# Two gated cross-attention layers with low-rank and ternary feed-forward blocks

A Trainium2 kernel in raw Bass, and a series of changes to it. Each change is traced through the code, then its result is given.

The kernel runs in phases: `load_phase` loads and transposes the inputs, `attention_phase` runs for each layer over eight groups of four heads, and `low_rank_phase` and `ternary_phase` compute the feed-forward parts. Most operands of the large products are split into a high float32r part made by the Scalar engine and a low remainder made by the Vector or Pool engine. A `Norm` passes each of eight 128-token tiles through `vector_stats`, `pool_rstd`, `vector_apply`, `tensor_transpose`, `scalar_high` and `vector_low`. In attention every engine walks the same `STEPS`, with the middle groups in a `Fori` loop. Inside a phase the order between engines comes from semaphores that count completed instructions, and `wait_count` turns a group and an index into the count to wait for.

## The inputs

The reference program's inputs, by name, type and shape:

~~~text
x: float32 [16, 64, 512]
ctx_4096: float32 [16, 64, 512]
pos_BxS2: int32 [16, 64]
mask_BxSxS2_ik0: int32 [16, 64, 64]
mask_BxSxS2_ff0: float32 [16, 64, 64]
g_xattn: float32 [2]
g_ffn: float32 [2]
L0_xattn_Wq: float32 [512, 4096]
L0_xattn_Wk: float32 [512, 1024]
L0_xattn_Wv: float32 [512, 1024]
L0_xattn_Wo: float32 [4096, 512]
L0_ffn_A: float32 [8, 16, 512]
L0_ffn_B: float32 [8, 512, 16]
L0_ffn_Wr: float32 [8, 512]
L0_ffn_br: float32 [8]
L1_xattn_wq: float32 [512, 4096]
L1_xattn_wk: float32 [512, 1024]
L1_xattn_wv: float32 [512, 1024]
L1_xattn_wo: float32 [4096, 512]
L1_ffn_gate_t: int32 [1792, 512]
L1_ffn_up_t: int32 [1792, 512]
L1_ffn_down_t: int32 [512, 1792]
L1_ffn_gate_s: float32 [1792]
L1_ffn_up_s: float32 [1792]
L1_ffn_down_s: float32 [512]
~~~

## The kernel

This version passes the check below. Parts that the changes do not touch are left out, as marked.

~~~python
from contextlib import ExitStack
import concourse.bass as bass
from concourse import mybir
P = 128
F32 = mybir.dt.float32
F32R = mybir.dt.float32r
I32 = mybir.dt.int32
U8 = mybir.dt.uint8
ALU = mybir.AluOpType
ACT = mybir.ActivationFunctionType
AX_X = mybir.AxisListType.X
BATCH, SEQ, DM = 16, 64, 512
TOK = BATCH * SEQ
NT = TOK // P
KC = DM // P
HALF = TOK // 2
D = 128
NG, HPG = 8, 4
SCALE = float(D) ** -0.5
MAX_POS = 512
EPS = 1e-5
FF = 1792
FFT = FF // P
NFP = FFT // 2
RH, RR = 8, 16
LAYERS = 2
PREFETCHED_LOW_RANK = 16 * (3 + RH)
PREFETCHED = PREFETCHED_LOW_RANK + 16 * 4
class Group:
    def __init__(self, added, register=None):
        self.added, self.register = added, register
    def __add__(self, n):
        return Group(self.added + n, self.register)
    def within(self, first, end):
        return self.register is not None or first <= self.added < end
    def number(self, per_group, c):
        c += self.added * per_group
        return c if self.register is None else self.register * per_group + c
    def count(self, per_group, c):
        assert self.register is None or (1 + self.added) * per_group + c > 0
        return self.number(per_group, c)
def wait_count(eng, sem, g, per_group, c):
    value = g.count(per_group, c)
    if not isinstance(value, int) or value > 0:
        eng.wait_ge(sem, value)
def back(g, t):
    return (g, t - 1) if t else (g + -1, NT - 1)
def ahead(g, t):
    return (g, t + 1) if t < NT - 1 else (g + 1, 0)
PROJ = {
    2: [("q", 0, 0)],
    3: [("q", 1, 0)],
    4: [("q", 2, 0), ("k", 0, 0)],
    5: [("q", 3, 0), ("v", 0, 0)],
    6: [("q", 0, 1), ("x", 0, 0)],
    7: [("q", 1, 1), ("v", 0, 1)],
    0: [("q", 2, 1), ("k", 0, 1)],
    1: [("q", 3, 1), ("x", 0, 1)],
}
STEPS = [2, 3, 4, 5, 6, 7, 0, 1]
UNITS = [u for t in STEPS for u in PROJ[t]]
ROPES = [u for u in UNITS if u[0] in "qk"]
NU, NR = len(UNITS), len(ROPES)
FIRST_HALF_ROPES = sum(u[2] == 0 for u in ROPES)
SPLIT_Q = {7: (2, 0), 0: (1, 1), 1: (1, 2), 2: (1, 3)}
PASSES = ((0, 0), (0, 1), (1, 0))
def proj_group(g, t):
    return g + 1 if t >= 2 else g
class Chip:
    def __init__(self, nc, ctx):
        self.nc, self.ctx = nc, ctx
    def sb(self, name, shape, dt=F32):
        return self.ctx.enter_context(self.nc.sbuf_tensor(name, shape, dt))
    def parts(self, name, shape):
        return [self.sb(f"{name}_{n}", shape, F32R) for n in ("hi", "lo")]
    def bank(self, name):
        return self.ctx.enter_context(self.nc.psum_tensor(name, [P, 512], F32))
def by_batch(ap):
    return ap.rearrange("p (b s) -> p b s", s=SEQ)
def by_chunk(ap):
    return ap.rearrange("p (c n) -> p c n", c=KC)
class Norm:
    def __init__(self, nc, sems, m, name, x_res, xn_parts, ring, banks, ident):
        self.nc, self.x_res, self.xn_parts, self.ring, self.banks, self.ident = nc, x_res, xn_parts, ring, banks, ident
        self.stats, self.mv = m.sb(name + "stats", [P, 2, 6]), m.sb(name + "mv", [P, NT, 2])
        self.var_eps, self.power, self.rstd = (m.sb(name + n, [P, NT]) for n in ("var_eps", "power", "rstd"))
        self.stats_done, self.aggr_done, self.eps_done, self.power_ready, self.rstd_ready, self.xn_ready, self.tr_done, self.hi, self.lo = (
            sems(name + n) for n in ("stats", "aggr", "eps", "power", "rstd", "xn", "tr", "hi", "lo"))
    def vector_stats(self, dve, t):
        self.nc.vector.bn_stats(self.stats[:, t % 2, :], self.x_res[:, t, :]).then_inc(self.stats_done, 1)
        dve.wait_ge(self.stats_done, t + 1)
        self.nc.vector.bn_aggr(self.mv[:, t, :], self.stats[:, t % 2, :]).then_inc(self.aggr_done, 1)
        dve.wait_ge(self.aggr_done, t + 1)
        self.nc.vector.tensor_scalar(self.var_eps[:, t:t + 1], self.mv[:, t, 1:2], EPS, None, ALU.add).then_inc(self.eps_done, 1)
    def pool_setup(self, pool):
        self.nc.gpsimd.memset(self.power[:], -0.5).then_inc(self.power_ready, 1)
        pool.wait_ge(self.power_ready, 1)
    def pool_rstd(self, pool, t):
        pool.wait_ge(self.eps_done, t + 1)
        self.nc.gpsimd.tensor_tensor(self.rstd[:, t:t + 1], self.var_eps[:, t:t + 1], self.power[:, t:t + 1], ALU.pow).then_inc(self.rstd_ready, 1)
    def vector_apply(self, dve, t):
        dve.wait_ge(self.rstd_ready, t + 1)
        if t >= 2:
            dve.wait_ge(self.tr_done, t - 1)
        self.nc.vector.tensor_scalar(self.ring[:, t % 2, :], self.x_res[:, t, :], self.mv[:, t, 0:1], self.rstd[:, t:t + 1],
                                     ALU.subtract, ALU.mult).then_inc(self.xn_ready, 1)
    def tensor_transpose(self, pe, t):
        n = len(self.banks)
        pe.wait_ge(self.xn_ready, t + 1)
        if t >= n:
            pe.wait_ge(self.lo, t - n + 1)
        for k in range(KC):
            last = self.nc.tensor.transpose(self.banks[t % n][:, k * P:(k + 1) * P], self.ring[:, t % 2, k * P:(k + 1) * P], self.ident[:])
        last.then_inc(self.tr_done, 1)
    def scalar_high(self, act, t):
        act.wait_ge(self.tr_done, t + 1)
        self.nc.scalar.activation(self.xn_parts[0][:, :, t * P:(t + 1) * P], by_chunk(self.banks[t % len(self.banks)][:]),
                                  ACT.Copy).then_inc(self.hi, 1)
    def vector_low(self, dve, t):
# ... lines 120 to 122 left out
class Weights:
    def __init__(self, nc, m, sem, arrays):
        self.nc, self.arrays = nc, arrays
        self.wq_raw, self.wq = m.sb("wq_raw", [P, 2, KC, D]), m.parts("wq", [P, HPG, KC, D])
        self.wk_raw, self.wk = m.sb("wk_raw", [P, KC, D]), m.parts("wk", [P, KC, D])
        self.wv_raw, self.wv = m.sb("wv_raw", [P, KC, D]), m.parts("wv", [P, KC, D])
        self.wo_raw, self.wo = m.sb("wo_raw", [P, HPG, DM]), m.parts("wo", [P, HPG, DM])
        self.wq_loaded = [sem(f"wq_loaded{i}") for i in range(2)]
        self.wk_loaded, self.wv_loaded, self.wo_loaded = (sem(n) for n in ("wk_loaded", "wv_loaded", "wo_loaded"))
        self.wq_hi, self.wq_lo, self.wk_hi, self.wk_lo, self.wv_hi, self.wv_lo, self.wo_hi, self.wo_lo_pool, self.wo_lo_dve = (
            sem(n) for n in ("wq_hi", "wq_lo", "wk_hi", "wk_lo", "wv_hi", "wv_lo", "wo_hi", "wo_lo_pool", "wo_lo_dve"))
    def source(self, which, g, layer):
        if g.register is None:
            layer = g.added // NG
        return self.arrays[layer][which], g + -NG * layer
    def load_wq(self, sp, g, h, layer):
        w, i = self.source(0, g, layer)
        wait_count(sp, self.wq_lo, g, HPG, h - 1)
        sp.dma_start(self.wq_raw[:, h % 2], w.rearrange("(c p) n -> p c n", p=P)[:, :, bass.ds(i.number(HPG * D, h * D), D)])\
          .then_inc(self.wq_loaded[h % 2], 16)
    def load_wk(self, sp, g, layer):
        w, i = self.source(1, g, layer)
        wait_count(sp, self.wk_lo, g, 1, 0)
        sp.dma_start(self.wk_raw[:], w.rearrange("(c p) n -> p c n", p=P)[:, :, bass.ds(i.number(D, 0), D)]).then_inc(self.wk_loaded, 16)
    def load_wv(self, sp, g, layer):
        w, i = self.source(2, g, layer)
        wait_count(sp, self.wv_lo, g, 1, 0)
        sp.dma_start(self.wv_raw[:], w.rearrange("(c p) n -> p c n", p=P)[:, :, bass.ds(i.number(D, 0), D)]).then_inc(self.wv_loaded, 16)
    def load_wo(self, sp, g, layer):
        w, i = self.source(3, g, layer)
        wait_count(sp, self.wo_lo_pool, g, 2, 0)
        wait_count(sp, self.wo_lo_dve, g, 2, 0)
        sp.dma_start(self.wo_raw[:], w[bass.ds(i.number(HPG * D, 0), HPG * D), :].rearrange("(h p) n -> p h n", p=P)).then_inc(self.wo_loaded, 16)
    def high_wq(self, act, g, h):
        wait_count(act, self.wq_loaded[h % 2], g, 32, 16 * (h // 2) + 16)
# ... lines 158 to 164 left out
    def high_wo(self, act, g):
        wait_count(act, self.wo_loaded, g, 16, 16)
        for h in (0, 2, 1, 3):
            self.nc.scalar.activation(self.wo[0][:, h], self.wo_raw[:, h], ACT.Copy).then_inc(self.wo_hi, 1)
    def low_wq(self, pool, g, h):
        wait_count(pool, self.wq_hi, g, HPG, h + 1)
        self.nc.gpsimd.tensor_tensor(self.wq[1][:, h], self.wq_raw[:, h % 2], self.wq[0][:, h].bitcast(F32), ALU.subtract).then_inc(self.wq_lo, 1)
    def low_wk(self, pool, g):
        wait_count(pool, self.wk_hi, g, 1, 1)
        self.nc.gpsimd.tensor_tensor(self.wk[1][:], self.wk_raw[:], self.wk[0][:].bitcast(F32), ALU.subtract).then_inc(self.wk_lo, 1)
    def low_wv(self, pool, g):
        wait_count(pool, self.wv_hi, g, 1, 1)
        self.nc.gpsimd.tensor_tensor(self.wv[1][:], self.wv_raw[:], self.wv[0][:].bitcast(F32), ALU.subtract).then_inc(self.wv_lo, 1)
    def low_wo_pool(self, pool, g):
        for i, h in enumerate((0, 1)):
            wait_count(pool, self.wo_hi, g, HPG, 2 * i + 1)
            self.nc.gpsimd.tensor_tensor(self.wo[1][:, h], self.wo_raw[:, h], self.wo[0][:, h].bitcast(F32), ALU.subtract).then_inc(self.wo_lo_pool, 1)
    def low_wo_vector(self, dve, g):
        for i, h in enumerate((2, 3)):
            wait_count(dve, self.wo_hi, g, HPG, 2 * i + 2)
            self.nc.vector.tensor_tensor(self.wo[1][:, h], self.wo_raw[:, h], self.wo[0][:, h].bitcast(F32), ALU.subtract).then_inc(self.wo_lo_dve, 1)
def load_phase(nc, sems, w, ctx_in, x_in, pos_in, tab_in, tab1_in, gx_in, gf_in, mask_in, x_res, ctx_parts, xn_parts, tables, rope1,
               x_mask, hidden, shown, gates, ident):
    with ExitStack() as c:
# ... lines 189 to 200 left out
        tr = [m.bank(f"ld_tr{i}") for i in range(3)]
        norm = Norm(nc, sems, m, "n0_", x_res, xn_parts, ring, [m.bank(f"ld_nt{i}") for i in range(3)], ident)
        tb = [m.bank(f"ld_tb{i}") for i in range(2)]
        x_loaded = [sems(f"ld_x{t}") for t in range(NT)]
# ... lines 205 to 208 left out
        tab_hi_ready, tab_lo_ready, pos_step, onehot_ready, tab_mm, tab_out, gate_done, mask_done = (
            sems("ld_" + n) for n in ("tab_hi", "tab_lo", "pos_step", "onehot", "tab_mm", "tab_out", "gates", "mask_done"))
        first = Group(0)
        block = c.enter_context(nc.Block())
        @block.sync
        def _(sp):
            for t in range(NT):
                sp.dma_start(x_res[:, t, :], x_in[t * P:(t + 1) * P, :]).then_inc(x_loaded[t], 16)
                if t == 1:
                    w.load_wq(sp, first, 0, 0)
                    w.load_wq(sp, first, 1, 0)
            w.load_wk(sp, first, 0)
            w.load_wv(sp, first, 0)
            w.load_wo(sp, first, 0)
            for half in range(2):
                sp.dma_start(x_mask[half * SEQ:(half + 1) * SEQ].bitcast(I32), mask_in.rearrange("b q k -> q b k")).then_inc(mask_loaded, 16)
            w.load_wq(sp, first, 2, 0)
            w.load_wq(sp, first, 3, 0)
            sp.dma_start(rope1[:], tab1_in).then_inc(rope_loaded, 16)
            sp.wait_ge(rope_loaded, 16)
        @block.scalar
        def _(act):
            def load_ctx(t):
                act.dma_start(ctx_nat[:, t % 4, :], ctx_in[t * P:(t + 1) * P, :]).then_inc(ctx_loaded[t], 16)
            for t in range(4):
                load_ctx(t)
                if t == 1:
                    act.dma_start(pos_i[:], pos_in).then_inc(pos_loaded, 16)
                    act.dma_start(tab[:], tab_in).then_inc(tab_loaded, 16)
            act.dma_start(gate_raw[:, 0:2], gx_in).then_inc(gate_loaded, 16)
            act.dma_start(gate_raw[:, 2:4], gf_in).then_inc(gate_loaded, 16)
            for t in range(NT + 2):
                if t < NT:
                    act.wait_ge(ctx_tr, t + 1)
                    nc.scalar.activation(ctx_parts[0][:, :, t * P:(t + 1) * P], by_chunk(tr[t % 3][:]), ACT.Copy).then_inc(ctx_hi, 1)
                    if t + 4 < NT:
                        load_ctx(t + 4)
                if t >= 2:
                    norm.scalar_high(act, t - 2)
                if t in (3, 4, 7, 8):
                    w.high_wq(act, first, (3, 4, 7, 8).index(t))
                if t == 5:
                    w.high_wk(act, first)
                if t == 6:
                    w.high_wv(act, first)
            w.high_wo(act, first)
            act.wait_ge(gate_loaded, 32)
            nc.scalar.activation(gates[:], gate_raw[:], ACT.Tanh).then_inc(gate_done, 1)
            for n in range(2):
                for h in range(2):
                    act.wait_ge(tab_mm, 2 * n + h + 1)
                    nc.scalar.activation(tables[:, n, h * HALF:(h + 1) * HALF], tb[h][:], ACT.Copy).then_inc(tab_out, 1)
        @block.gpsimd
        def _(pool):
            nc.gpsimd.memset(ident[:], 0.0).then_inc(ident_zero, 1)
            pool.wait_ge(ident_zero, 1)
            nc.gpsimd.affine_select(out=ident[:], in_=ident[:], compare_op=ALU.not_equal, fill=1.0, base=0,
                                    pattern=[[-1, P]], channel_multiplier=1).then_inc(ident_ready, 1)
            nc.gpsimd.iota(rowid_i[:], pattern=[[P, MAX_POS // P]], base=0, channel_multiplier=1).then_inc(rowid_ready, 1)
            norm.pool_setup(pool)
            for t in range(NT):
                norm.pool_rstd(pool, t)
                if t in (3, 4):
                    w.low_wq(pool, first, t - 3)
                if t == 5:
                    w.low_wk(pool, first)
                if t == 6:
                    w.low_wv(pool, first)
            w.low_wq(pool, first, 2)
            w.low_wq(pool, first, 3)
            w.low_wo_pool(pool, first)
        @block.vector
        def _(dve):
            def low_ctx(t):
                dve.wait_ge(ctx_hi, t + 1)
                nc.vector.tensor_tensor(ctx_parts[1][:, :, t * P:(t + 1) * P], by_chunk(tr[t % 3][:]),
                                        ctx_parts[0][:, :, t * P:(t + 1) * P].bitcast(F32), ALU.subtract).then_inc(ctx_lo, 1)
            for t in range(NT + 2):
                if t < NT:
                    dve.wait_ge(x_loaded[t], 16)
                    norm.vector_stats(dve, t)
                    low_ctx(t)
                if 1 <= t <= NT:
                    norm.vector_apply(dve, t - 1)
                if t == 3:
                    dve.wait_ge(tab_loaded, 16)
                    nc.vector.tensor_copy(tab_parts[0][:], tab[:]).then_inc(tab_hi_ready, 1)
                    dve.wait_ge(tab_hi_ready, 1)
                    nc.vector.tensor_tensor(tab_parts[1][:], tab[:], tab_parts[0][:].bitcast(F32), ALU.subtract).then_inc(tab_lo_ready, 1)
                    dve.wait_ge(rowid_ready, 1)
                    nc.vector.tensor_copy(rowid[:], rowid_i[:]).then_inc(pos_step, 1)
                    dve.wait_ge(pos_loaded, 16)
                    nc.vector.tensor_copy(posf[:], pos_i[:]).then_inc(pos_step, 1)
                    dve.wait_ge(pos_step, 2)
                    nc.vector.tensor_scalar(wrap, posf[:], 0.0, float(MAX_POS), ALU.is_lt, ALU.mult).then_inc(pos_step, 1)
                    dve.wait_ge(pos_step, 3)
                    nc.vector.tensor_tensor(posf[:], posf[:], wrap, ALU.add).then_inc(pos_step, 1)
                    dve.wait_ge(pos_step, 4)
                    nc.vector.tensor_scalar(wrap, posf[:], 0.0, float(MAX_POS - 1), ALU.max, ALU.min).then_inc(pos_step, 1)
                    dve.wait_ge(pos_step, 5)
                    for q in range(MAX_POS // P):
                        nc.vector.tensor_scalar(onehot[:, q, :], wrap, rowid[:, q:q + 1], None, ALU.is_equal).then_inc(onehot_ready, 1)
                if t >= 2:
                    norm.vector_low(dve, t - 2)
            w.low_wo_vector(dve, first)
            dve.wait_ge(mask_loaded, 32)
            nc.vector.tensor_scalar(hidden[:], x_mask[:].bitcast(I32), 0, None, ALU.is_equal).then_inc(mask_done, 1)
            nc.vector.tensor_scalar(shown[:], x_mask[:].bitcast(I32), 0, None, ALU.not_equal).then_inc(mask_done, 1)
        @block.tensor
        def _(pe):
            pe.wait_ge(ident_ready, 1)
            for t in range(NT + 1):
                if t < NT:
                    pe.wait_ge(ctx_loaded[t], 16)
                    if t >= 3:
                        pe.wait_ge(ctx_lo, t - 2)
                    for k in range(KC):
                        last = nc.tensor.transpose(tr[t % 3][:, k * P:(k + 1) * P], ctx_nat[:, t % 4, k * P:(k + 1) * P], ident[:])
                    last.then_inc(ctx_tr, 1)
                if t >= 1:
                    norm.tensor_transpose(pe, t - 1)
            pe.wait_ge(onehot_ready, MAX_POS // P)
            pe.wait_ge(tab_lo_ready, 1)
            for n in range(2):
                for h in range(2):
                    if n:
                        pe.wait_ge(tab_out, h + 1)
                    steps = [(q, part) for q in range(MAX_POS // P) for part in tab_parts]
                    for i, (q, part) in enumerate(steps):
                        last = nc.tensor.matmul(tb[h][:], part[:, q, n, :], onehot[:, q, h * HALF:(h + 1) * HALF],
                                                start=(i == 0), stop=(i == len(steps) - 1))
                    last.then_inc(tab_mm, 1)
class AttentionSignals:
    def __init__(self, sem):
        self.proj_done, self.s_done, self.t_done, self.pv_done, self.o_done = (
            sem(n) for n in ("proj_done", "s_done", "t_done", "pv_done", "o_done"))
        self.rot_ready, self.sin_done, self.cos_done, self.rope_done, self.vT_ready, self.v_hi, self.v_lo = (
            sem(n) for n in ("rot_ready", "sin_done", "cos_done", "rope_done", "vT_ready", "v_hi", "v_lo"))
        self.s_read, self.s_masked, self.mx_ready, self.shifted, self.exp_ready, self.total_ready, self.inv_ready, self.prob_ready = (
            sem(n) for n in ("s_read", "s_masked", "mx_ready", "shifted", "exp_ready", "total_ready", "inv_ready", "prob_ready"))
        self.probT_hi, self.probT_lo, self.oT_hi, self.oT_lo, self.acc_done = (
            sem(n) for n in ("probT_hi", "probT_lo", "oT_hi", "oT_lo", "acc_done"))
def attention_phase(nc, sems, layer, w, sig, masks, cos, sin, gate, x_res, xn_parts, ctx_parts, prefetch, ident):
    first_group, end_group = layer * NG, (layer + 1) * NG
    with ExitStack() as c:
        m = Chip(nc, c)
        name = f"a{layer}_"
        qT = m.sb(name + "qT", [P, BATCH, HPG, SEQ])
        kT = m.sb(name + "kT", [P, BATCH, SEQ])
        vT = m.sb(name + "vT", [P, HALF])
# ... lines 359 to 370 left out
        def in_layer(g):
            return g.within(first_group, end_group)
        def weights_due(g):
            return g.within(first_group + 1, min(end_group, LAYERS * NG - 1) + 1)
# ... lines 375 to 385 left out
        def run_steps(eng, step):
            def body(g):
                for t in STEPS:
                    step(g if t >= 2 else g + 1, t)
            body(Group(first_group - 1))
            body(Group(first_group))
            with eng.Fori(first_group + 1, end_group - 2) as g:
                body(Group(0, g))
            body(Group(end_group - 2))
            body(Group(end_group - 1))
            step(Group(end_group), 2)
        @block.sync
        def _(sp):
            def step(g, t):
                if t == 2:
                    for h in range(2):
                        if weights_due(g + 2):
                            w.load_wq(sp, g + 2, h, layer)
                elif t == 3 and weights_due(g + 2):
                    w.load_wv(sp, g + 2, layer)
                elif t == 4 and weights_due(g + 2):
                    w.load_wk(sp, g + 2, layer)
                elif t == 0 and weights_due(g + 1):
                    w.load_wq(sp, g + 1, 2, layer)
                elif t == 1 and weights_due(g + 1):
                    w.load_wq(sp, g + 1, 3, layer)
                    w.load_wo(sp, g + 1, layer)
            if layer == 1:
                prefetch(sp)
            run_steps(sp, step)
            if layer == 0:
                sp.wait_ge(sig.rope_done, end_group * NR)
                prefetch(sp)
        @block.tensor
        def _(pe):
            def project(g, t, which):
# ... lines 422 to 438 left out
                else:
                    if kind == "q":
                        wait_count(pe, w.wq_lo, g, HPG, h + 1)
                        weights, moving = [part[:, h] for part in w.wq], xn_parts
                    elif kind == "k":
# ... lines 444 to 484 left out
            def output(g, t):
# ... lines 486 to 490 left out
                wait_count(pe, sig.acc_done, g, NT, t)
                for h in range(HPG):
                    for n, (a, b) in enumerate(PASSES):
                        last = nc.tensor.matmul(o_bank[:], oT[a][:, t % 2, h].rearrange("p b s -> p (b s)"), w.wo[b][:, h, :],
                                                start=(h == 0 and n == 0), stop=(h == HPG - 1 and n == 2))
                last.then_inc(sig.o_done, 1)
            def step(g, t):
# ... lines 498 to 507 left out
                if 2 <= n < NT + 2:
                    norm.tensor_transpose(pe, n - 2)
            run_steps(pe, step)
        @block.scalar
        def _(act):
            def rotate_or_copy(g, t, which):
                if (found := unit_at(g, t, which)) is None:
                    return
                g, unit = found
# ... lines 517 to 550 left out
            def split_k_or_v(g, kind):
                if weights_due(g):
                    wait_count(act, sig.proj_done, g + -1, NU, UNITS.index((kind, 0, 1)) + 1)
                    (w.high_wk if kind == "k" else w.high_wv)(act, g)
            def split_wo(g):
                if weights_due(g):
                    wait_count(act, sig.o_done, g, NT, 0)
                    w.high_wo(act, g)
            def step(g, t):
                n = norm_step(g, t)
                gb, tb = back(g, t)
                heads_high(gb, tb)
                rotate_or_copy(gb, tb, 1)
                if 3 <= n < NT + 3:
                    norm.scalar_high(act, n - 3)
                probs_high(g, t)
                exponentials(*ahead(g, t))
                rotate_or_copy(g, t, 0)
                if t in SPLIT_Q:
                    split_wq(g + SPLIT_Q[t][0], SPLIT_Q[t][1])
                if t == 2:
                    split_k_or_v(g + 1, "v")
                if t == 3:
                    split_k_or_v(g + 1, "k")
                if t == 0:
                    split_wo(g)
            run_steps(act, step)
        @block.gpsimd
        def _(pool):
            def times_sin(g, t, which):
                if (found := unit_at(g, t, which)) is None or found[1][0] not in "qk":
                    return
                g, unit = found
                r = ROPES.index(unit)
                wait_count(pool, sig.rot_ready, g, 2 * NR, 2 * r + 2)
                nc.gpsimd.tensor_tensor(by_batch(rot[:, r % 2, :]), by_batch(rot[:, r % 2, :]), sin(unit[2]), ALU.mult).then_inc(sig.sin_done, 1)
            def step(g, t):
                gb, tb = back(g, t)
                times_sin(gb, tb, 1)
                times_sin(g, t, 0)
                if t in SPLIT_Q and weights_due(g + SPLIT_Q[t][0]):
                    w.low_wq(pool, g + SPLIT_Q[t][0], SPLIT_Q[t][1])
                if t == 2 and weights_due(g + 1):
                    w.low_wv(pool, g + 1)
                if t == 3 and weights_due(g + 1):
                    w.low_wk(pool, g + 1)
                if t == 0 and weights_due(g):
                    w.low_wo_pool(pool, g)
                n = norm_step(g, t)
                if 1 <= n < NT + 1:
                    norm.pool_rstd(pool, n - 1)
            norm.pool_setup(pool)
            run_steps(pool, step)
        @block.vector
        def _(dve):
            def rotary_or_low(g, t, which):
                if (found := unit_at(g, t, which)) is None:
                    return
                g, unit = found
                kind, _, half = unit
                bank = proj_bank[UNITS.index(unit) % 2]
                if kind == "x":
                    wait_count(dve, sig.v_hi, g, 2, half + 1)
                    tiles = slice(NT // 2 * half, NT // 2 * (half + 1))
                    nc.vector.tensor_tensor(v[1][:, tiles, :], bank[:].rearrange("p (t d) -> p t d", d=D), v[0][:, tiles, :].bitcast(F32),
                                            ALU.subtract).then_inc(sig.v_lo, 1)
                if kind not in "qk":
                    return
                r = ROPES.index(unit)
                wait_count(dve, sig.rot_ready, g, 2 * NR, 2 * r + 2)
                wait_count(dve, sig.rope_done, g, NR, r)
                nc.vector.tensor_tensor(by_batch(qcos[:]), by_batch(bank[:]), cos(half), ALU.mult).then_inc(sig.cos_done, 1)
                wait_count(dve, sig.cos_done, g, NR, r + 1)
                wait_count(dve, sig.sin_done, g, NR, r + 1)
                wait_count(dve, sig.s_done, g + -1, NT, NT // 2 * (half + 1))
                nc.vector.tensor_tensor(heads_of(unit), by_batch(qcos[:]), by_batch(rot[:, r % 2, :]), ALU.add).then_inc(sig.rope_done, 1)
            def softmax(g, t):
                if not in_layer(g):
                    return
                b = slice(2 * t, 2 * t + 2)
                both_pairs = [P, 2, 2 * SEQ]
                pairs = sc[:].rearrange("p (a n) -> p a n", a=2)
                bank = s_bank[:, 0:256].rearrange("p (a n) -> p a n", a=2)
                def for_tile(mask):
                    return mask[:, b, :].rearrange("p b k -> p (b k)").unsqueeze(1).to_broadcast(both_pairs)
                wait_count(dve, sig.exp_ready, g, NT, t)
                wait_count(dve, sig.s_done, g, NT, t + 1)
                if len(masks) == 2:
                    nc.vector.scalar_tensor_tensor(out=pairs, in0=bank, scalar=SCALE, in1=for_tile(masks[0]),
                                                   op0=ALU.mult, op1=ALU.mult).then_inc(sig.s_read, 1)
                    wait_count(dve, sig.s_read, g, NT, t + 1)
                    nc.vector.scalar_tensor_tensor(out=pairs, in0=for_tile(masks[1]), scalar=-1e9, in1=pairs,
                                                   op0=ALU.mult, op1=ALU.add).then_inc(sig.s_masked, 1)
                    wait_count(dve, sig.s_masked, g, NT, t + 1)
                else:
                    nc.vector.scalar_tensor_tensor(out=pairs, in0=bank, scalar=SCALE, in1=for_tile(masks[0]),
                                                   op0=ALU.mult, op1=ALU.add).then_inc(sig.s_read, 1)
                    wait_count(dve, sig.s_read, g, NT, t + 1)
                rows = [P, 4, SEQ]
                sc4 = by_batch(sc[:])
                pr4 = by_batch(prob[:, t % 2, :])
                nc.vector.reduce_max(mx[:], sc4, AX_X).then_inc(sig.mx_ready, 1)
                wait_count(dve, sig.mx_ready, g, NT, t + 1)
                nc.vector.tensor_tensor(sc4, sc4, mx[:].unsqueeze(2).to_broadcast(rows), ALU.subtract).then_inc(sig.shifted, 1)
                wait_count(dve, sig.exp_ready, g, NT, t + 1)
                nc.vector.reduce_sum(total[:], pr4, AX_X).then_inc(sig.total_ready, 1)
                wait_count(dve, sig.total_ready, g, NT, t + 1)
                nc.vector.reciprocal(inv[:], total[:]).then_inc(sig.inv_ready, 1)
                wait_count(dve, sig.inv_ready, g, NT, t + 1)
                nc.vector.tensor_tensor(pr4, pr4, inv[:].unsqueeze(2).to_broadcast(rows), ALU.mult).then_inc(sig.prob_ready, 1)
            def probs_low(g, t):
                if not in_layer(g):
                    return
                wait_count(dve, sig.probT_hi, g, NT, t + 1)
                nc.vector.tensor_tensor(probT[1][:, t % 2, :], t_bank[:, 0:256], probT[0][:, t % 2, :].bitcast(F32), ALU.subtract)\
                  .then_inc(sig.probT_lo, 1)
            def heads_low(g, t):
                if not in_layer(g):
                    return
                for b2 in range(2):
                    wait_count(dve, sig.oT_hi, g, 2 * NT, 2 * t + b2 + 1)
                    nc.vector.tensor_tensor(oT[1][:, t % 2, :, b2, :], by_batch(pv_bank[b2][:, 0:256]),
                                            oT[0][:, t % 2, :, b2, :].bitcast(F32), ALU.subtract).then_inc(sig.oT_lo, 1)
            def accumulate(g, t):
                if not in_layer(g):
                    return
                wait_count(dve, sig.o_done, g, NT, t + 1)
                nc.vector.scalar_tensor_tensor(out=x_res[:, t, :], in0=o_bank[:], scalar=gate, in1=x_res[:, t, :],
                                               op0=ALU.mult, op1=ALU.add).then_inc(sig.acc_done, 1)
            def step(g, t):
                n = norm_step(g, t)
                gb, tb = back(g, t)
                heads_low(gb, tb)
                rotary_or_low(gb, tb, 1)
                if 2 <= n < NT + 2:
                    norm.vector_apply(dve, n - 2)
                probs_low(g, t)
                softmax(*ahead(g, t))
                rotary_or_low(g, t, 0)
                if 3 <= n < NT + 3:
                    norm.vector_low(dve, n - 3)
                accumulate(gb, tb)
                if 1 <= n < NT + 1:
                    wait_count(dve, sig.acc_done, gb, NT, tb + 1)
                    norm.vector_stats(dve, n - 1)
                if t == 0 and weights_due(g):
                    w.low_wo_vector(dve, g)
            run_steps(dve, step)
def low_rank_phase(nc, sems, a_nat, wr_nat, b_nat, br, prefetched, mask_in, x_mask, x_res, xn_parts, gates, ident):
    RD = RH * RR
    HT = NT // 2
    with ExitStack() as c:
        m = Chip(nc, c)
        awT = m.parts("lr_awT", [P, KC, RD + RH])
        bT = m.sb("lr_bT", [P, DM])
        low = m.sb("lr_low", [P, NT, RD + RH])
        logit, shifted, expd, score = (m.sb("lr_" + n, [P, NT, RH]) for n in ("logit", "shifted", "expd", "score"))
        mx, total, inv = (m.sb("lr_" + n, [P, NT]) for n in ("mx", "total", "inv"))
        lowS = m.sb("lr_lowS", [P, NT, RD])
        lowT = m.sb("lr_lowT", [P, 2, P])
        gate = m.sb("lr_gate", [P, 1])
        ring = m.sb("lr_ring", [P, 2, DM])
        tr = [m.bank(f"lr_tr{i}") for i in range(2)]
        lo_bank = [m.bank(f"lr_lo{i}") for i in range(2)]
        lt_bank = [m.bank(f"lr_lt{i}") for i in range(2)]
        o_bank = [m.bank(f"lr_o{i}") for i in range(2)]
        norm = Norm(nc, sems, m, "n2_", x_res, xn_parts, ring, tr, ident)
        wt_tr, wt_hi, wt_lo, bT_ready, low_mm, low_out, chain, exp_done, lowS_ready, lt_tr, lt_out, o_done, acc_done, gate_ready, mask_loaded = (
            sems("lr_" + n) for n in ("wt_tr", "wt_hi", "wt_lo", "bT", "low_mm", "low_out", "chain", "exp", "lowS", "lt_tr", "lt_out", "o_done",
                                      "acc", "gate", "mask"))
        block = c.enter_context(nc.Block())
        def by_rows(bank, n):
            return bank[:, 0:KC * n].rearrange("p (c n) -> p c n", c=KC)
        WT = [(by_rows(tr[0], RD), slice(0, RD)), (by_rows(tr[1], RH), slice(RD, RD + RH))]
# ... lines 725 to 729 left out
        def _(sp):
            for half in range(2):
                sp.dma_start(x_mask[half * SEQ:(half + 1) * SEQ], mask_in.rearrange("b q k -> q b k")).then_inc(mask_loaded, 16)
            sp.wait_ge(mask_loaded, 32)
        @block.tensor
        def _(pe):
# ... lines 736 to 753 left out
            for t in range(NT + 3):
# ... lines 755 to 767 left out
                if t >= 3:
                    norm.tensor_transpose(pe, t - 3)
        @block.scalar
        def _(act):
            act.wait_ge(wt_tr, 1)
            for bank, cols in WT:
                nc.scalar.activation(awT[0][:, :, cols], bank, ACT.Copy).then_inc(wt_hi, 1)
            act.wait_ge(wt_tr, 2)
            nc.scalar.activation(bT[:], o_bank[0][:], ACT.Copy).then_inc(bT_ready, 1)
            for t in range(NT):
                act.wait_ge(low_mm, t + 1)
                nc.scalar.activation(low[:, t, :], lo_bank[t % 2][:, 0:RD + RH], ACT.Copy).then_inc(low_out, 1)
                if t == HT + 1:
                    exponentials(act, 0)
            exponentials(act, 1)
            for t in range(NT + 3):
                if t < NT:
                    act.wait_ge(lt_tr, t + 1)
                    if t >= 2:
                        act.wait_ge(o_done, t - 1)
                    nc.scalar.activation(lowT[:, t % 2, :], lt_bank[t % 2][:, 0:P], ACT.Copy).then_inc(lt_out, 1)
                if t >= 3:
                    norm.scalar_high(act, t - 3)
        @block.gpsimd
        def _(pool):
            norm.pool_setup(pool)
            for t in range(NT):
                norm.pool_rstd(pool, t)
        @block.vector
        def _(dve):
            nc.vector.tensor_scalar(gate[:], gates[:, 2:3], float(2 * RH), None, ALU.mult).then_inc(gate_ready, 1)
            for n, (bank, cols) in enumerate(WT):
                dve.wait_ge(wt_hi, n + 1)
                nc.vector.tensor_tensor(awT[1][:, :, cols], bank, awT[0][:, :, cols].bitcast(F32), ALU.subtract).then_inc(wt_lo, 1)
            for half in range(2):
# ... lines 803 to 820 left out
                nc.vector.tensor_tensor(lowS[:, tiles].rearrange("p t (h r) -> p t h r", r=RR),
                                        low[:, tiles, 0:RD].rearrange("p t (h r) -> p t h r", r=RR),
                                        score[:, tiles].unsqueeze(3).to_broadcast([P, HT, RH, RR]), ALU.mult).then_inc(lowS_ready, 1)
            dve.wait_ge(gate_ready, 1)
            for t in range(NT + 2):
                if t < NT:
                    dve.wait_ge(o_done, t + 1)
                    nc.vector.scalar_tensor_tensor(out=x_res[:, t, :], in0=o_bank[t % 2][:], scalar=gate[:, 0:1], in1=x_res[:, t, :],
                                                   op0=ALU.mult, op1=ALU.add).then_inc(acc_done, 1)
                if 1 <= t <= NT:
                    norm.vector_apply(dve, t - 1)
# ... lines 832 to 836 left out
def ternary_phase(nc, sems, gate_in, up_in, down_in, down_s_in, first_pair, scales_nat, prefetched, x_res, xn_parts, gates, out, ident):
    with ExitStack() as c:
# ... lines 839 to 863 left out
        TR = [(0, 0), (1, 0), (0, 1), (1, 1), (2, 0), (2, 1)]
        UNITS_FF = [(0, 0), (1, 0), (0, 1), (1, 1)]
# ... lines 866 to 877 left out
        def _(sp):
            def load(i):
                if not i.valid():
                    return
                wait_count(sp, cast, i, 3, 0)
                for n, view in enumerate((gate_v, up_v)):
                    if i.register is not None or i.added > 0:
                        sp.dma_start(nat_i[:, n].rearrange("p (f d) -> p f d", f=2), view[:, bass.ds(i.number(2, 0), 2), :])\
                          .then_inc(loaded[n], 16)
                sp.dma_start(nat_i[:, 2].rearrange("p (c f) -> p c f", c=KC), down_v[:, :, bass.ds(i.number(2 * P, 0), 2 * P)]).then_inc(loaded[2], 16)
            load(Pair(0))
            sp.dma_start(down_s[:], down_s_in.unsqueeze(0).to_broadcast([P, DM])).then_inc(down_s_loaded, 16)
            load(Pair(1))
            with sp.Fori(1, NFP - 1) as i:
                load(Pair(1, i))
            for t in range(NT):
                sp.wait_ge(final, 2 * t + 2)
                sp.dma_start(out[t * P:(t + 1) * P, :], x_res[:, t, :]).then_inc(written, 16)
            sp.wait_ge(written, 16 * NT)
# ... lines 897 to 999 left out
        def _(dve):
            def cast_to_float(i, n):
                wait_count(dve, loaded[n], i, 16, 16 if n == 2 else 0)
                wait_count(dve, tr_done, i, len(TR), (-2, -2, 0)[n])
                first = n < 2 and i.register is None and i.added == 0
                nc.vector.tensor_copy(nat[:, n], first_pair[n] if first else nat_i[:, n]).then_inc(cast, 1)
            def low_part(i, n):
                if not i.valid():
# ... lines 1008 to 1014 left out
            def hidden_product(i, n):
# ... lines 1016 to 1019 left out
                nc.vector.scalar_tensor_tensor(out=hid[:, n % 2, :], in0=u_bank[n % 2][:], scalar=scale, in1=silu[:, n % 2, :],
                                               op0=ALU.mult, op1=ALU.mult).then_inc(hid_ready, 1)
            def hidden_low(i, n):
                f, half = UNITS_FF[n]
# ... lines 1024 to 1027 left out
            def accumulate(i, t):
# ... lines 1029 to 1032 left out
                if i.register is None and i.added == NFP - 1:
                    dve.wait_ge(acc_done, NT * (NFP - 1) + t + 1)
                    nc.vector.tensor_tensor(acc[:, t, :], acc[:, t, :], down_sg[:], ALU.mult).then_inc(final, 1)
                    dve.wait_ge(final, 2 * t + 1)
                    nc.vector.tensor_tensor(x_res[:, t, :], acc[:, t, :], x_res[:, t, :], ALU.add).then_inc(final, 1)
# ... lines 1038 to 1072 left out
            dve.wait_ge(down_s_loaded, 16)
            nc.vector.tensor_scalar(down_sg[:], down_s[:], gates[:, 3:4], None, ALU.mult).then_inc(setup, 1)
            dve.wait_ge(setup, 2)
            run_pairs(dve, iteration)
            for t in range(4, NT):
                accumulate(Pair(NFP - 1), t)
def flamingo(nc, a, out):
    with ExitStack() as c:
        m = Chip(nc, c)
        in_use, lasting = [], []
        def sems(name):
            in_use.append(nc.alloc_semaphore(name=name))
            return in_use[-1]
        def lasting_sem(name):
            lasting.append(nc.alloc_semaphore(name=name))
# ... lines 1088 to 1153 left out
_INS = ['x', 'ctx_4096', 'pos_BxS2', 'mask_BxSxS2_ik0', 'mask_BxSxS2_ff0', 'g_xattn', 'g_ffn', 'L0_xattn_Wq', 'L0_xattn_Wk',
        'L0_xattn_Wv', 'L0_xattn_Wo', 'L0_ffn_A', 'L0_ffn_B', 'L0_ffn_Wr', 'L0_ffn_br', 'L1_xattn_wq', 'L1_xattn_wk', 'L1_xattn_wv',
        'L1_xattn_wo', 'L1_ffn_gate_t', 'L1_ffn_up_t', 'L1_ffn_down_t', 'L1_ffn_gate_s', 'L1_ffn_up_s', 'L1_ffn_down_s']
def kernel(**inputs):
# ... lines 1158 to 1164 left out
    aps = {name: nc.dram_tensor(f"in_{name}", x.shape, _mybir.dt.from_np(x.dtype), kind="ExternalInput").ap() for name, x in arrays.items()}
    out = nc.dram_tensor("out", (TOK, DM), _mybir.dt.float32, kind="ExternalOutput").ap()
# ... lines 1167 to 1170 left out
~~~

## The check

Each version is built for the chip and then run in the instruction-level simulator with its race detector on. The run must end, and the outputs must be finite and agree with the reference within bounds. A version can fail by a data race (a PSUM bank conflict among them), a semaphore race, a deadlock, NaN or inf, wrong values, a read of memory that it has not written, or a refusal by the build. The simulator fills memory that was never written with NaN and refuses most reads of bytes that still belong to an earlier tile.

## Change 1, to the kernel above

~~~diff
--- before.py
+++ after.py
@@ -574,6 +574,8 @@
                     split_k_or_v(g + 1, "k")
                 if t == 0:
                     split_wo(g)
+                if n == NT + 2:
+                    norm.scalar_high(act, NT - 1)
             run_steps(act, step)
         @block.gpsimd
         def _(pool):
~~~

This change adds, at the end of the Scalar engine's `step` in `attention_phase`, a call of `norm.scalar_high` for tile `NT - 1` when `n == NT + 2`. Two things are to be checked: whether every write of that tile's `xn_parts[0]` is ordered against the read in `norm.vector_low`, and whether each wait on `hi` still stands for the tile it names.

At `n == NT + 2` the Scalar `step` already satisfies `if 3 <= n < NT + 3:` and calls `norm.scalar_high(act, n - 3)`, where n - 3 is 7, that is `NT - 1`. The added line names the same tile in the same step, so `self.xn_parts[0][:, :, t * P:(t + 1) * P]` is written twice for t = 7. The only wait in `scalar_high` is `act.wait_ge(self.tr_done, t + 1)`, with the value 8 both times. PE's transposes raise it, so it places the second write neither after Vector's use of the tile nor after the first write, whose end is signalled by `hi`.

Both writes sit on one queue, yet the Trainium skill's page "ScalarE: Activation LUTs" says that back-to-back ACTIVATEs overlap. The second write starts without the first being known complete: a write-write race on these columns.

`hi` rises once per call, to 8 after the eight tiles and to 9 after the extra call. Tile 7 is the last, so counts 1 to 8 keep their meaning, and the pair of writes decides.

Verdict: it fails with a data race.

Result: the version failed with a data race.

~~~text
RaceCondition: Single-core race (core 0)
WRITE(xnT_hi) without proper synchronization with prior op WRITE(xnT_hi) which is Activation instruction #579, but this WRITE is only synchronized with Activation instructions through #577.
Prior Instruction I-3211 : ACT Activation wait:S[n1_tr]>=8 out=[dt.float32r@xnT_hi_set+896:[[4096, 128], [1024, 4], [1, 128]]] in=[dt.float32@a0_proj1_set:[[512, 128], [1, 512]], 0, 1, 0] func=ActivationFunctionType.Copy  update:S[n1_hi]++1
Current Instruction I-3213 : ACT Activation wait:S[n1_tr]>=8 out=[dt.float32r@xnT_hi_set+896:[[4096, 128], [1024, 4], [1, 128]]] in=[dt.float32@a0_proj1_set:[[512, 128], [1, 512]], 0, 1, 0] func=ActivationFunctionType.Copy  update:S[n1_hi]++1
~~~

## Change 2, to the kernel above

~~~diff
--- before.py
+++ after.py
@@ -268,11 +268,11 @@
             norm.pool_setup(pool)
             for t in range(NT):
                 norm.pool_rstd(pool, t)
-                if t in (3, 4):
-                    w.low_wq(pool, first, t - 3)
+                if t in (2, 3):
+                    w.low_wq(pool, first, t - 2)
+                if t == 4:
+                    w.low_wk(pool, first)
                 if t == 5:
-                    w.low_wk(pool, first)
-                if t == 6:
                     w.low_wv(pool, first)
             w.low_wq(pool, first, 2)
             w.low_wq(pool, first, 3)
~~~

This change moves the Pool engine's calls of `low_wq` for heads 0 and 1, `low_wk` and `low_wv` in `load_phase` one tile earlier in the `pool_rstd` loop. Two things are to be checked: whether `wq_hi`, `wk_hi` and `wv_hi` can reach the awaited counts with only the `rstd` columns produced by then, and whether `wq_lo` still rises only after `wq_raw` has been read.

Scalar calls `high_wq` for heads 0 and 1, `high_wk` and `high_wv` at its t = 3, 4, 5 and 6. To get there it needs `ctx_tr` at t + 1 and, through `norm.scalar_high(act, t - 2)`, `tr_done` at t - 1. PE transposes context tile t after `norm.tensor_transpose(pe, t - 2)`, so both conditions need `rstd` columns 0 to t - 2 only. Pool now waits after `pool_rstd` of tiles 2, 3, 4 and 5, with columns 0 to t - 1 produced, one more than needed. The loads of these weights carry counts of -1 or 0, which `wait_count` drops. Each awaited count is reached.

`low_wq` reads `self.wq_raw[:, h % 2]` and raises `wq_lo` on completion, which by the Trainium skill's page "GPSIMD Engine Reference" covers the reads and writes of all eight cores. Heads keep the order 0, 1, 2, 3. `load_wq` for heads 2 and 3 waits for `h - 1`, that is 1 and 2, so each slot is refilled after its reader has finished.

Verdict: it passes the check.

Result: the version passed the check.

## Change 3, to the kernel above

~~~diff
--- before.py
+++ after.py
@@ -682,8 +682,6 @@
                 gb, tb = back(g, t)
                 heads_low(gb, tb)
                 rotary_or_low(gb, tb, 1)
-                if 2 <= n < NT + 2:
-                    norm.vector_apply(dve, n - 2)
                 probs_low(g, t)
                 softmax(*ahead(g, t))
                 rotary_or_low(g, t, 0)
@@ -695,6 +693,8 @@
                     norm.vector_stats(dve, n - 1)
                 if t == 0 and weights_due(g):
                     w.low_wo_vector(dve, g)
+            if layer == 0:
+                w.low_wo_vector(dve, Group(0))
             run_steps(dve, step)
 def low_rank_phase(nc, sems, a_nat, wr_nat, b_nat, br, prefetched, mask_in, x_mask, x_res, xn_parts, gates, ident):
     RD = RH * RR
~~~

This change removes `norm.vector_apply` from the Vector engine's `step` in `attention_phase` and, in layer 0, calls `w.low_wo_vector` for `Group(0)` before `run_steps`. Two things are to be checked: whether `wo_lo_dve` rises only as often as its waits, such as that in `load_wo`, assume, and whether `ring` is filled and `xn_ready` reaches the count awaited in `norm.tensor_transpose`.

`low_wo_vector` raises `wo_lo_dve` twice, after reading heads 2 and 3 of `wo_raw`. `load_phase` already calls it for `first`, which is `Group(0)`, so the count is 2 when layer 0 begins. The added call waits for `wo_hi` at 2 and 4, both met by group 0's `high_wo`, and brings the count to 4.

SP's `load_wo` for group 2, issued at t = 1 with g = 1, waits for `wo_lo_dve` at 2 * 2 = 4. That value was to mean that Vector had read group 1's heads 2 and 3, which it does at t = 0 with g = 1 after waiting for `wo_hi` at 6 and 8. Now the wait holds beforehand. The other wait, `wo_lo_pool` at 4, covers Pool's heads 0 and 1. The transfer can overwrite `wo_raw` while Vector reads group 1 from it, a race.

Without `vector_apply`, `ring` is not filled and `xn_ready` stays 0, so `tensor_transpose` would block at 1. That lies later: the norm takes `x_res`, to which `accumulate` adds through all eight groups.

Verdict: it fails with a data race.

Result: the version failed with a data race.

~~~text
RaceCondition: Single-core race (core 0)
WRITE(wo_raw) without proper synchronization with prior op READ(wo_raw) which is DVE instruction #208, but this WRITE is only synchronized with DVE instructions through #201. The current op is SDMA packets on HWDGE queue of SP (qSPDynamicHW) engines 0,1,2,3,4,5,6,7,8,9,10,11,12,13,14,15 (#31 on engine 0).
Prior Instruction I-3764 : DVE TensorTensor wait:S[wo_hi]>=6 out=[dt.float32r@wo_lo_set+1024:[[2048, 128], [1, 512]]] in=[dt.float32@wo_raw_set+1024:[[2048, 128], [1, 512]], dt.float32@wo_hi_set+1024:[[2048, 128], [1, 512]]] op=AluOpType.subtract  update:S[wo_lo_dve]++1
[cut]
~~~
